# A change to a kernel

A Trainium2 kernel in raw Bass. Each change is traced through the code before it is run; then its result is given, and at the end why.

## The inputs

From the reference program:

~~~python
kernel_name = 'mk_dlrm_tower_d1_rec_r8_f7c4b3'
~~~

The reference program's inputs, by name, type and shape:

~~~text
r_dense_t: float32 [2048, 256]
ids: int32 [2048, 26]
tbl_0: float32 [12500, 64]
tbl_1: float32 [1250, 64]
tbl_2: float32 [125000, 64]
tbl_3: float32 [12500, 64]
tbl_4: float32 [1000, 64]
tbl_5: float32 [12500, 64]
tbl_6: float32 [1000, 64]
tbl_7: float32 [12500, 64]
tbl_8: float32 [125000, 64]
tbl_9: float32 [1000, 64]
tbl_10: float32 [1000, 64]
tbl_11: float32 [1000, 64]
tbl_12: float32 [1000, 64]
tbl_13: float32 [125000, 64]
tbl_14: float32 [12500, 64]
tbl_15: float32 [1250, 64]
tbl_16: float32 [1000, 64]
tbl_17: float32 [1250, 64]
tbl_18: float32 [1250, 64]
tbl_19: float32 [12500, 64]
tbl_20: float32 [12500, 64]
tbl_21: float32 [1000, 64]
tbl_22: float32 [12500, 64]
tbl_23: float32 [1000, 64]
tbl_24: float32 [1250, 64]
tbl_25: float32 [1250, 64]
W_top1: float32 [768, 512]
b_top1: float32 [512]
W_top2: float32 [512, 256]
b_top2: float32 [256]
W_top3: float32 [256, 1]
L0_rec_Wd: float32 [128, 256]
L0_rec_gd: float32 [128]
L0_rec_bd: float32 [128]
L0_rec_Ws: float32 [128, 64]
L0_rec_gs: float32 [128]
L0_rec_bs: float32 [128]
L0_rec_Wsi: float32 [32, 26]
L0_rec_gsi: float32 [32]
L0_rec_bsi: float32 [32]
L0_rec_Wl: float32 [512, 528]
L0_rec_gl: float32 [512]
L0_rec_bl: float32 [512]
~~~

## The kernel

This version passes the check below.

~~~python
from contextlib import ExitStack
import numpy as np
import concourse.bass as bass
from concourse import mybir
F32 = mybir.dt.float32
I32 = mybir.dt.int32
ALU = mybir.AluOpType
ACT = mybir.ActivationFunctionType
AX = mybir.AxisListType
P = 128
B = 2048
NS = 26
D = 64
E = 128
PR = 32
MAXD = 512
KEEP = 384
DD = 256
H1, H2 = 512, 256
EPS = 1e-5
UNIT = 128
NU = B // UNIT
BLK = 64
TILES = BLK * NS // P
COLS = 2 * D
SUP = 256
NSUP = B // SUP
GRP = 16
ZC = PR + 2
C0 = 2
CZ = C0 + ZC
SLOTS = 6
SPAN = ((0, 11, 2, 2), (11, 23, 4, 2), (23, 32, 6, 0))
BASE = (0, 22, 70)
QS = 8
KT1 = (KEEP + DD) // P
EB = 3
DB = 4
GROUPS = ((0, 4), (4, 7), (7, 10), (10, 13))
PIECES = ((0, 2), (2, 4), (4, 6))
HALVES = ((0, 2), (2, 4)), ((4, 6), (6, 7)), ((7, 9), (9, 10)), ((10, 12), (12, 13))
WIDE = 2
TILE = PR * WIDE
ROUNDS = ((0, 4), (4, 8))
NR = len(ROUNDS)
def first_sample(t):
    return P * t // NS
def mix_pieces(h):
    out = []
    for t in range(GRP * NS * h // P, (GRP * NS * (h + 1) - 1) // P + 1):
        lo = max(GRP * h, first_sample(t))
        hi = min(GRP * (h + 1) - 1, (P * t + P - 1) // NS)
        out.append((t, lo, hi - lo + 1))
    return out
TURN_AT, GRAM_AT, SCALE_AT, MIX_AT, PROJ_AT, CHAIN_AT, PROD_AT, ZOUT_AT = 1, 1, 1, 2, 2, 2, 4, 4
XCOL_AT, SUMCOL_AT, MOVE_AT, FLAT_AT, TURNZ_AT, GAINZ_AT = 3, 4, 7, 9, 12, 13
TOP1_AT, TOP2_AT, TOP3_AT = (18, 19, 20), 24, 25
LAST = NSUP - 1
TAIL = 8 * LAST + 7
LAST1_AT, LAST2_AT, LAST3_AT = (TAIL + 7, TAIL + 8), (TAIL + 8, TAIL + 9), (TAIL + 9, TAIL + 10)
RELU1_AT, RELU2_AT = (TAIL + 8, TAIL + 9), (TAIL + 9, TAIL + 10)
STEPS = TAIL + 12
def chunk(s, lag):
    c = s - lag
    return (c // 4, c % 4) if 0 <= c < 4 * NU else None
def unit(s, lag):
    c = s - lag
    return c // 4 if c >= 0 and c % 4 == 0 and c // 4 < NU else None
def sup(s, lag):
    c = s - lag
    return c // 8 if c >= 0 and c % 8 == 0 and c // 8 < NSUP else None
def x_of(s, part):
    if s == part:
        return 0
    i = sup(s, part - 3)
    return i if i else None
def top1_of(s, part):
    if s == TAIL + (4, 4, 5)[part]:
        return LAST - 1
    j = sup(s, TOP1_AT[part])
    return j if j is not None and j < LAST - 1 else None
def top2_of(s):
    if s == TAIL + 6:
        return LAST - 1
    j = sup(s, TOP2_AT)
    return j if j is not None and j < LAST - 1 else None
def top3_of(s):
    if s == TAIL + 7:
        return LAST - 1
    j = sup(s, TOP3_AT)
    return j if j is not None and j < LAST - 1 else None
def col_of(s, lag):
    if s == lag:
        return 0
    u = unit(s, lag - 1)
    return u if u else None
def flat_of(s):
    if s > TAIL:
        return {TAIL + 2: (NU - 2, (0,)), TAIL + 3: (NU - 2, (1, 2)), TAIL + 6: (NU - 1, (0, 1, 2))}.get(s)
    for piece in range(3):
        u = unit(s, FLAT_AT + piece)
        if u is not None:
            return u, (piece,)
    return None
def turn_z_of(s):
    if s > TAIL + 1:
        return {TAIL + 4: NU - 2, TAIL + 7: NU - 1}.get(s)
    return unit(s, TURNZ_AT)
def gains_z_of(s):
    if s > TAIL + 2:
        return {TAIL + 5: NU - 2, TAIL + 8: NU - 1}.get(s)
    return unit(s, GAINZ_AT)
def half_of(s, steps):
    return steps.index(s) if s in steps else None
def dlrm(nc, x_in, out):
    with ExitStack() as ctx:
        def sb(name, shape, dt=F32):
            return ctx.enter_context(nc.sbuf_tensor(name, shape, dt))
        def ps(name):
            return ctx.enter_context(nc.psum_tensor(name, [P, 512], F32))
        def sem(name):
            return ctx.enter_context(nc.semaphore(name))
        ids = sb("ids", [P, NU * 2 * TILES], I32)
        row0 = sb("row0", [P, 2 * TILES], I32)
        eye = sb("eye", [P, P])
        ones = sb("ones", [P, P])
        epsc = sb("epsc", [P, 1])
        wt2 = sb("wt2", [P, E])
        gsb = sb("gsb", [P, E])
        wc2 = sb("wc2", [P, P])
        gram_w = sb("gram_w", [P, P])
        proj = sb("proj", [P, E])
        mixrows = sb("mixrows", [P, TILES, PR])
        mixmask = sb("mixmask", [P, TILES, 6])
        mix_w = sb("mix_w", [P, TILES, 6, PR])
        cvec = sb("cvec", [P, PR])
        biasc = sb("biasc", [P, PR])
        small = sb("small", [P, 24])
        vecs = sb("vecs", [P, 21])
        gscol, gdcol, bdcol, gpcol, bpcol = (vecs[:, c:c + 1] for c in range(5))
        bscol, growcol = vecs[:, 5:6], vecs[:, 20:21]
        glc, blc = vecs[:, 6:9], vecs[:, 9:12]
        b1c, b2c, w3c = vecs[:, 12:16], vecs[:, 16:18], vecs[:, 18:20]
        gq = sb("gq", [P, SLOTS])
        bq = sb("bq", [P, QS])
        wdt = sb("wdt", [P, 2, E])
        wz = sb("wz", [P, SLOTS, MAXD])
        w1 = sb("w1", [P, KT1, H1])
        w2 = sb("w2", [P, 4, H2])
        sel = sb("sel", [P, 4, P])
        emb = sb("emb", [P, EB, TILES, COLS])
        embt = sb("embt", [P, 2, 512])
        prod = sb("prod", [P, TILES, COLS])
        wsib = prod[:, :, :].rearrange("p t c -> p (t c)")[:, 0:PR * NS].rearrange("p (v n) -> p v n", n=NS)
        var = sb("var", [P, 2 * TILES])
        std = sb("std", [P, 2 * TILES])
        us = sb("us", [P, 2, 512])
        tt = sb("tt", [P, 2, UNIT // WIDE, ZC, WIDE])
        sq = sb("sq", [P, 2 * GRP, PR])
        ssum = sb("ssum", [P, 2, 2 * GRP])
        sstd = sb("sstd", [P, 2, 2 * GRP])
        zbig = sb("zbig", [P, 2, WIDE, CZ, 32])
        wfull = sb("wfull", [P, QS, MAXD])
        zs = sb("zs", [P, 4, SLOTS, 32])
        zr = sb("zr", [P, SLOTS, P])
        zt = sb("zt", [P, 3, SUP])
        zt_last = sb("zt_last", [P, 3, SUP])
        h1 = sb("h1", [P, 4, SUP])
        h2 = sb("h2", [P, 2, SUP])
        wx = h1[:, 0:2, :].rearrange("p c b -> p (c b)")
        zn = sb("zn", [P, KEEP])
        part = sb("part", [P, MAXD])
        hst = sb("hst", [P, 6])
        hmv = sb("hmv", [P, 2])
        hstd = sb("hstd", [P, 1])
        hrs = sb("hrs", [P, 1])
        dense = sb("dense", [P, DB, 2, SUP])
        xb = sb("xb", [P, 2, E])
        xs = sb("xs", [P, SUP])
        xsum = sb("xsum", [P, 2, 4, 32])
        xst = sb("xst", [P, 2, 6])
        xmv = sb("xmv", [P, 2, 2])
        xstd = sb("xstd", [P, 2])
        xrs = sb("xrs", [P, 2])
        yrow = sb("yrow", [1, SUP])
        bank_t, bank_g, bank_u = ps("bank_t"), ps("bank_g"), ps("bank_u")
        bank_y = [ps("bank_y0"), ps("bank_y1")]
        bank_z = ps("bank_z")
        bank_h, bank_m = ps("bank_h"), ps("bank_m")
        last_banks = (bank_t, bank_u, bank_y[0], bank_y[1])
        ld_ids, ld_small, ld_late, ld_mlp = sem("ld_ids"), sem("ld_small"), sem("ld_late"), sem("ld_mlp")
        ids_ok = sem("ids_ok")
        emb_in = [[sem(f"emb_in{e}_{c}") for c in range(4)] for e in range(EB)]
        dense_in = [sem(f"dense_in{c}") for c in range(DB)]
        pre_v, pre_p, pre_a = sem("pre_v"), sem("pre_p"), sem("pre_a")
        late_v, late_p, part_ok, ones_ok = sem("late_v"), sem("late_p"), sem("part_ok"), sem("ones_ok")
        turned, embt_ok, grammed, prod_ok = sem("turned"), sem("embt_ok"), sem("grammed"), sem("prod_ok")
        var_ok, vclip_ok, std_ok, rstd_ok, scaled = (
            sem("var_ok"), sem("vclip_ok"), sem("std_ok"), sem("rstd_ok"), sem("scaled"))
        mixed, u_ok, projected = sem("mixed"), sem("u_ok"), sem("projected")
        y_ok, sq_ok, ssum_ok, sstd_ok, srs_ok, t_ok = (
            sem("y_ok"), sem("sq_ok"), sem("ssum_ok"), sem("sstd_ok"), sem("srs_ok"), sem("t_ok"))
        xcol_ok, z_done, zc_ok, sumcol_ok = sem("xcol_ok"), sem("z_done"), sem("zc_ok"), sem("sumcol_ok")
        zs_in, zs_rest, zr_ok = [sem("zs_in0"), sem("zs_in1")], sem("zs_rest"), sem("zr_ok")
        flat_done, hst_ok, hmv_ok, hstd_ok, hrs_ok, zn_ok = (
            sem("flat_done"), sem("hst_ok"), sem("hmv_ok"), sem("hstd_ok"), sem("hrs_ok"), sem("zn_ok"))
        znt_done, zt_ok = sem("znt_done"), sem("zt_ok")
        top1_done, h1_ok = sem("top1_done"), sem("h1_ok")
        last_done = sem("last_done")
        top2_done, h2_ok, top3_done, y_out = sem("top2_done"), sem("h2_ok"), sem("top3_done"), sem("y_out")
        x_done, xst_ok, xmv_ok, xstd_ok, xrs_ok, xn_ok, xt_done, xs_ok, sx_done, sx_ok = (
            sem("x_done"), sem("xst_ok"), sem("xmv_ok"), sem("xstd_ok"), sem("xrs_ok"), sem("xn_ok"),
            sem("xt_done"), sem("xs_ok"), sem("sx_done"), sem("sx_ok"))
        stored = sem("stored")
        N_SMALL = 9
        N_LATE = 6
        def after(eng, s, value):
            if value > 0:
                eng.wait_ge(s, value)
        def rows_from(b, j, part):
            v0, v1, rows, col = SPAN[part]
            low = TILE * (j // WIDE) + j % WIDE + WIDE * v0
            return zbig[low:low + WIDE * (v1 - v0 - 1) + 1:WIDE, b, j % WIDE, col:col + SLOTS * rows, :]
        def rows_to(j, part):
            v0, v1, rows, col = SPAN[part]
            return zs[BASE[part]:BASE[part] + (v1 - v0) * rows, j]
        block = ctx.enter_context(nc.Block())
        @block.gpsimd
        def _(pool):
            pool.wait_ge(ids_ok, 1)
            for u in range(NU):
                e = u % EB
                for c in range(4):
                    after(pool, mixed, 4 * (u - EB) + min(c + 2, 4))
                    after(pool, turned, 4 * u + c - 1)
                    for part, (t0, t1) in enumerate(HALVES[c]):
                        if part == 1:
                            after(pool, z_done, NR * (4 * u + c - 5) + 1)
                        for t in range(t0, t1):
                            for a in range(2):
                                col = 2 * TILES * u + 2 * t + a
                                pool.indirect_dma_start(
                                    emb[:, e, t, D * a:D * a + D], None, x_in["tables"],
                                    bass.IndirectOffsetOnAxis(ap=ids[:, col:col + 1], axis=0),
                                ).then_inc(emb_in[e][c], 16)
            pool.wait_ge(zc_ok, 4 * NR * NU)
            pool.wait_ge(sumcol_ok, NU)
            pool.wait_ge(zr_ok, NU - 1)
            for j in range(2, 4):
                for part in range(3):
                    pool.dma_start(rows_to(j, part), rows_from((NU - 1) % 2, j, part)
                                  ).then_inc(zs_rest, 16)
        @block.sync
        def _(sp):
            def load_dense(i):
                after(sp, top1_done, 2 * (i - DB) + 2)
                sp.dma_start(dense[:, i % DB, :, :], x_in["dense"][:, :, SUP * i:SUP * i + SUP]
                             ).then_inc(dense_in[i % DB], 16)
            sp.dma_start(ids[:, :], x_in["ids"]).then_inc(ld_ids, 16)
            sp.dma_start(row0[:, :], x_in["row0"]).then_inc(ld_ids, 16)
            sp.dma_start(wt2[0:D, :], x_in["wst"]).then_inc(ld_small, 16)
            sp.dma_start(wt2[D:P, :], x_in["wst"]).then_inc(ld_small, 16)
            sp.dma_start(eye[:, :], x_in["eye"]).then_inc(ld_small, 16)
            sp.dma_start(gsb[:, :], x_in["gs"].partition_broadcast(P)).then_inc(ld_small, 16)
            sp.dma_start(vecs[:, :], x_in["vecs"]).then_inc(ld_small, 16)
            sp.dma_start(wdt[:, :, :], x_in["wdt"]).then_inc(ld_small, 16)
            sp.dma_start(mixrows[:, :, :], x_in["mixrows"]).then_inc(ld_small, 16)
            sp.dma_start(mixmask[:, :, :], x_in["mixmask"]).then_inc(ld_small, 16)
            sp.dma_start(wsib, x_in["wsi"].partition_broadcast(P)).then_inc(ld_small, 16)
            load_dense(0)
            sp.dma_start(wfull[:, :, :], x_in["wfull"]).then_inc(ld_late, 16)
            sp.dma_start(bq[:, :], x_in["bq"]).then_inc(ld_late, 16)
            sp.dma_start(wz[:, :, :], x_in["wrows"]).then_inc(ld_late, 16)
            sp.dma_start(gq[:, :], x_in["gq"]).then_inc(ld_late, 16)
            sp.dma_start(wx, x_in["wx"]).then_inc(ld_late, 16)
            sp.dma_start(sel[:, :, :], x_in["sel"]).then_inc(ld_late, 16)
            for i in range(1, DB):
                load_dense(i)
            sp.dma_start(w1[:, :, :], x_in["w1"]).then_inc(ld_mlp, 16)
            sp.dma_start(w2[:, :, :], x_in["w2"]).then_inc(ld_mlp, 16)
            def move_products(u):
                sp.wait_ge(zc_ok, 4 * NR * (u + 1))
                sp.wait_ge(sumcol_ok, u + 1)
                after(sp, zr_ok, u)
                for j in range(4 if u < NU - 1 else 2):
                    for part in range(3):
                        sp.dma_start(rows_to(j, part), rows_from(u % 2, j, part)).then_inc(zs_in[u % 2], 16)
            for s in range(STEPS):
                u = unit(s, MOVE_AT)
                if u is not None:
                    move_products(u)
                i = sup(s, TOP2_AT)
                if i is not None and i + DB < NSUP:
                    load_dense(i + DB)
            sp.wait_ge(stored, 16 * NSUP)
        @block.tensor
        def _(pe):
            pe.wait_ge(pre_v, 3)
            pe.transpose(bank_t[:, 0:P], wt2[:, :], eye[:, :]).then_inc(pre_p, 1)
            pe.wait_ge(pre_a, 1)
            pe.matmul(bank_u[:, 0:D], wc2[:, :], wc2[:, 0:D], start=True, stop=True).then_inc(pre_p, 1)
            pe.wait_ge(pre_a, 3)
            def turn(u, k):
                e, (t0, t1) = u % EB, GROUPS[k]
                pe.wait_ge(emb_in[e][k], 16 * 2 * (t1 - t0) * (u // EB + 1))
                after(pe, embt_ok, 4 * u + k)
                after(pe, zc_ok, NR * (4 * u + k - 4) + 1)
                for t in range(t0, t1):
                    mm = pe.transpose(bank_t[:, P * (t - t0):P * (t - t0) + P], emb[:, e, t, :], eye[:, :])
                mm.then_inc(turned, 1)
            def gram(u, k):
                t0, t1 = GROUPS[k]
                pe.wait_ge(embt_ok, 4 * u + k + 1)
                after(pe, scaled, 4 * u + k)
                for t in range(t0, t1):
                    o = P * (t - t0)
                    mm = pe.matmul(bank_g[:, o:o + P], embt[:, k % 2, o:o + P], gram_w[:, :],
                                   start=True, stop=True)
                mm.then_inc(grammed, 1)
            def mix(u, h):
                e = u % EB
                pieces = mix_pieces(h)
                if u == 0 and h == 0:
                    pe.wait_ge(pre_v, 9)
                pe.wait_ge(scaled, 4 * u + h + 1)
                after(pe, u_ok, 4 * u + h)
                after(pe, zc_ok, NR * (4 * u + h - 2))
                for c, (t, lo, cnt) in enumerate(pieces):
                    o = PR * (lo - GRP * h)
                    w0 = PR * (lo - first_sample(t))
                    mm = pe.matmul(
                        bank_u[:, o:o + PR * cnt], emb[:, e, t, :],
                        mix_w[:, t, :, :].rearrange("p s v -> p (s v)")[:, w0:w0 + PR * cnt],
                        start=(c == 0), stop=(c == len(pieces) - 1), skip_group_check=True)
                mm.then_inc(mixed, 1)
            def project(u, h):
                pe.wait_ge(u_ok, 4 * u + h + 1)
                after(pe, y_ok, 2 * (4 * u + h))
                for a in range(2):
                    q = slice(D * a, D * a + D)
                    mm = pe.matmul(bank_y[a][:, :], proj[q, :], us[q, h % 2, :], start=True, stop=True)
                mm.then_inc(projected, 1)
            def products(u, h, i):
                if i == 0:
                    pe.wait_ge(t_ok, 4 * u + h + 1)
                    pe.wait_ge(xcol_ok, u + 1)
                after(pe, zc_ok, NR * (4 * u + h))
                o_bank = (bank_t, bank_u)[i]
                g0, g1 = ROUNDS[i]
                for g in range(g0, g1):
                    for q in range(4 // WIDE):
                        o = ZC * WIDE * (g - g0)
                        some = tt[:, u % 2, 4 // WIDE * (8 * h + g) + q, :, :].rearrange("p c w -> p (c w)")
                        mm = pe.matmul(o_bank[TILE * q:TILE * q + TILE, o:o + ZC * WIDE],
                                       some[:, C0 * WIDE:ZC * WIDE], some, start=True, stop=True)
                mm.then_inc(z_done, 1)
            def flat(u, piece):
                s0, s1 = PIECES[piece]
                if piece == 0:
                    pe.wait_ge(zr_ok, u + 1)
                    after(pe, zt_ok, u)
                    if u == 0:
                        pe.wait_ge(late_v, 7)
                for s in range(s0, s1):
                    mm = pe.matmul(bank_h[:, :], zr[:, s, :], wz[:, s, :],
                                   start=(s == 0), stop=(s == SLOTS - 1))
                if s1 == SLOTS:
                    mm.then_inc(flat_done, 1)
            def turn_z(u):
                pe.wait_ge(zn_ok, u + 1)
                for c in range(3):
                    mm = pe.transpose(bank_h[:, P * c:P * c + P], zn[:, P * c:P * c + P], eye[:, :])
                mm.then_inc(znt_done, 1)
            def top1(j, piece):
                if piece == 0:
                    pe.wait_ge(zt_ok, 2 * j + 2)
                    pe.wait_ge(sx_ok, min(j + 3, NSUP))
                    after(pe, y_out, j)
                    if j == 0:
                        pe.wait_ge(ld_mlp, 32)
                if piece == 2:
                    pe.wait_ge(h1_ok, 2 * j + 1)
                for c in ((0,), (1,), (2, 3))[piece]:
                    for t in (3, 4, 0, 1, 2):
                        rhs = zt[:, t, :] if t < 3 else dense[:, j % DB, t - 3, :]
                        mm = pe.matmul(bank_m[:, SUP * (c % 2):SUP * (c % 2) + SUP],
                                       w1[:, t, P * c:P * c + P], rhs, start=(t == 3), stop=(t == 2))
                if piece > 0:
                    mm.then_inc(top1_done, 1)
            def open_last():
                pe.wait_ge(y_ok, 8 * NU)
                pe.wait_ge(zc_ok, 4 * NR * NU)
                for c in range(4):
                    for t in (3, 4):
                        pe.matmul(last_banks[c][:, 0:UNIT], w1[:, t, P * c:P * c + P],
                                  dense[:, LAST % DB, t - 3, UNIT:2 * UNIT], start=(t == 3), stop=False)
            def last1(a):
                cols = slice(UNIT * a, UNIT * a + UNIT)
                pe.wait_ge(zt_ok, NU - 1 + a)
                if a == 0:
                    pe.wait_ge(scaled, 4 * NU)
                for c in range(4):
                    if a == 0:
                        o, first = bank_g[:, UNIT * c:UNIT * c + UNIT], (3, 4)
                    else:
                        o, first = last_banks[c][:, 0:UNIT], ()
                    for t in first + (0, 1, 2):
                        rhs = zt_last[:, t, cols] if t < 3 else dense[:, LAST % DB, t - 3, cols]
                        mm = pe.matmul(o, w1[:, t, P * c:P * c + P], rhs, start=(t == 3), stop=(t == 2))
                    if a == 1:
                        mm.then_inc(last_done, 1)
                if a == 0:
                    mm.then_inc(top1_done, 1)
            def last2(a):
                cols = slice(UNIT * a, UNIT * a + UNIT)
                pe.wait_ge(h1_ok, 2 * LAST + 1 + a)
                o = bank_h if a else bank_m
                if a == 0:
                    pe.wait_ge(y_out, LAST)
                else:
                    pe.wait_ge(zt_ok, NU)
                for c in range(2):
                    for t in range(4):
                        mm = pe.matmul(o[:, UNIT * c:UNIT * c + UNIT], w2[:, t, P * c:P * c + P],
                                       h1[:, t, cols], start=(t == 0), stop=(t == 3))
                mm.then_inc(top2_done, 1)
            def last3(a):
                cols = slice(UNIT * a, UNIT * a + UNIT)
                pe.wait_ge(h2_ok, LAST + 1 + a)
                pe.wait_ge(t_ok, 4 * NU)
                pe.wait_ge(zc_ok, 4 * NR * NU)
                for c in range(2):
                    mm = pe.matmul(bank_z[0:1, cols], w3c[:, c:c + 1], h2[:, c, cols],
                                   start=(c == 0), stop=(c == 1))
                mm.then_inc(top3_done, 1)
            def top2(j):
                pe.wait_ge(h1_ok, 2 * j + 2)
                pe.wait_ge(sx_ok, min(j + 4, NSUP))
                after(pe, y_out, j)
                for c in range(2):
                    for t in range(4):
                        mm = pe.matmul(bank_m[:, SUP * c:SUP * c + SUP], w2[:, t, P * c:P * c + P],
                                       h1[:, t, :], start=(t == 0), stop=(t == 3))
                mm.then_inc(top2_done, 1)
            def top3(j):
                pe.wait_ge(h2_ok, j + 1)
                for c in range(2):
                    mm = pe.matmul(bank_m[0:1, 0:SUP], w3c[:, c:c + 1], h2[:, c, :],
                                   start=(c == 0), stop=(c == 1))
                mm.then_inc(top3_done, 1)
            def dense_x(i):
                pe.wait_ge(dense_in[i % DB], 16 * (i // DB + 1))
                after(pe, sx_ok, i)
                after(pe, h1_ok, 2 * (i - 2))
                for a in range(2):
                    for c in range(2):
                        mm = pe.matmul(bank_m[:, E * a:E * a + E], dense[:, i % DB, c, P * a:P * a + P],
                                       wdt[:, c, :], start=(c == 0), stop=(c == 1))
                mm.then_inc(x_done, 1)
            def turn_x(i):
                pe.wait_ge(xn_ok, 2 * i + 2)
                for a in range(2):
                    mm = pe.transpose(bank_m[:, P * a:P * a + P], xb[:, a, :], eye[:, :])
                mm.then_inc(xt_done, 1)
            def sum_x(i):
                pe.wait_ge(xs_ok, i + 1)
                pe.matmul(bank_m[:, SUP:2 * SUP], ones[:, :], xs[:, :], start=True, stop=True
                          ).then_inc(sx_done, 1)
            def late(s):
                if s == 4:
                    pe.wait_ge(late_v, 2)
                    pe.matmul(bank_h[:, :], sel[:, 0, :], part[:, :], start=True, stop=True).then_inc(late_p, 1)
                if s == 5:
                    pe.wait_ge(late_v, 4)
                    pe.matmul(bank_h[:, :], sel[:, 1, :], part[:, :], start=True, stop=True).then_inc(late_p, 1)
                if s == 6:
                    pe.wait_ge(late_v, 5)
                    pe.matmul(bank_h[:, :], sel[:, 2, :], part[:, :], start=True, stop=True).then_inc(late_p, 1)
                if s == 7:
                    pe.wait_ge(late_v, 6)
                    pe.matmul(bank_h[:, :], sel[:, 3, :], wx, start=True, stop=True).then_inc(late_p, 1)
            for s in range(STEPS):
                c = chunk(s, TURN_AT)
                if c:
                    turn(*c)
                c = chunk(s, MIX_AT)
                if c:
                    mix(*c)
                c = chunk(s, GRAM_AT)
                if c:
                    gram(*c)
                c = chunk(s, PROJ_AT)
                if c:
                    project(*c)
                pd = chunk(s, PROD_AT)
                if pd and s >= TAIL:
                    products(*pd, 0)
                    products(*pd, 1)
                for piece in range(3):
                    j = top1_of(s, piece)
                    if j is not None:
                        top1(j, piece)
                uf = flat_of(s)
                if uf:
                    for piece in uf[1]:
                        flat(uf[0], piece)
                j = top2_of(s)
                if j is not None:
                    top2(j)
                if pd and s < TAIL:
                    products(*pd, 0)
                    products(*pd, 1)
                if s == TAIL + 6:
                    open_last()
                i = x_of(s, 0)
                if i is not None:
                    dense_x(i)
                i = x_of(s, 1)
                if i is not None:
                    turn_x(i)
                i = x_of(s, 2)
                if i is not None:
                    sum_x(i)
                u = turn_z_of(s)
                if u is not None:
                    turn_z(u)
                j = top3_of(s)
                if j is not None:
                    top3(j)
                a = half_of(s, LAST1_AT)
                if a is not None:
                    last1(a)
                a = half_of(s, LAST2_AT)
                if a is not None:
                    last2(a)
                a = half_of(s, LAST3_AT)
                if a is not None:
                    last3(a)
                late(s)
        @block.scalar
        def _(act):
            A = nc.scalar.activation
            act.wait_ge(pre_p, 1)
            act.copy(wc2[:, :], bank_t[:, 0:P]).then_inc(pre_a, 1)
            act.wait_ge(pre_p, 2)
            act.wait_ge(ones_ok, 1)
            act.mul(gram_w[0:D, 0:D], bank_u[0:D, 0:D], 1.0 / E).then_inc(pre_a, 1)
            act.mul(gram_w[D:P, D:P], bank_u[D:P, 0:D], 1.0 / E).then_inc(pre_a, 1)
            def rows_out(u, k):
                act.wait_ge(turned, 4 * u + k + 1)
                after(act, grammed, 4 * u + k - 1)
                w = P * (GROUPS[k][1] - GROUPS[k][0])
                act.copy(embt[:, k % 2, 0:w], bank_t[:, 0:w]).then_inc(embt_ok, 1)
            def root_e(u, k):
                act.wait_ge(vclip_ok, 4 * u + k + 1)
                c = slice(2 * GROUPS[k][0], 2 * GROUPS[k][1])
                A(std[:, c], var[:, c], ACT.Sqrt).then_inc(std_ok, 1)
            def mixed_out(u, h):
                act.wait_ge(mixed, 4 * u + h + 1)
                after(act, projected, 4 * u + h - 1)
                act.copy(us[:, h % 2, :], bank_u[:, :]).then_inc(u_ok, 1)
            def squares(u, h, a):
                act.wait_ge(y_ok, 2 * (4 * u + h) + a + 1)
                if a == 0:
                    after(act, ssum_ok, 4 * u + h)
                n = GRP // WIDE
                q0 = n * (2 * h + a)
                A(sq[:, GRP * a:GRP * a + GRP, :].rearrange("p (q w) v -> p q v w", w=WIDE),
                  tt[:, u % 2, q0:q0 + n, C0:ZC, :], ACT.Square).then_inc(sq_ok, 1)
            def root_s(u, h):
                act.wait_ge(ssum_ok, 4 * u + h + 1)
                A(sstd[:, h % 2, :], ssum[:, h % 2, :], ACT.Sqrt, bias=epsc[:, 0:1], scale=1.0 / PR
                  ).then_inc(sstd_ok, 1)
            def products_out(u, h, i):
                act.wait_ge(z_done, NR * (4 * u + h) + i + 1)
                if h == 0 and i == 0:
                    after(act, zs_in[u % 2], 12 * 16 * (u // 2))
                g0, g1 = ROUNDS[i]
                act.copy(zbig[:, u % 2, :, C0:CZ, 8 * h + g0:8 * h + g1],
                         (bank_t, bank_u)[i][:, 0:ZC * WIDE * (g1 - g0)].rearrange("p (g c w) -> p w c g", c=ZC, w=WIDE)
                         ).then_inc(zc_ok, 1)
            def z_rows(u):
                if u < NU - 1:
                    act.wait_ge(zs_in[u % 2], 12 * 16 * (u // 2 + 1))
                else:
                    act.wait_ge(zs_in[u % 2], 12 * 16 * (u // 2) + 6 * 16)
                    act.wait_ge(zs_rest, 6 * 16)
                after(act, flat_done, u)
                act.copy(zr[:, :, :].rearrange("p s (j g) -> p s j g", j=4),
                         zs[:, :, :, :].rearrange("p j s g -> p s j g")).then_inc(zr_ok, 1)
            def xcol(u):
                act.wait_ge(xs_ok, u // 2 + 1)
                after(act, z_done, 4 * NR * (u - 1))
                act.copy(tt[:, u % 2, :, 0, :],
                         xs[:, UNIT * (u % 2):UNIT * (u % 2) + UNIT].rearrange("p (q w) -> p q w", w=WIDE)
                         ).then_inc(xcol_ok, 1)
            def place_sum_x(u):
                act.wait_ge(sx_ok, u // 2 + 1)
                after(act, zs_in[u % 2], 12 * 16 * (u // 2))
                for q in range(4 // WIDE):
                    rows = slice(TILE * q, TILE * q + TILE)
                    ins = act.copy(zbig[rows, u % 2, :, 0, :], xsum[rows, u % 2, WIDE * q:WIDE * q + WIDE, :])
                ins.then_inc(sumcol_ok, 1)
            def root_x(i):
                act.wait_ge(xmv_ok, i + 1)
                A(xstd[:, :], xmv[:, :, 1], ACT.Sqrt, bias=epsc[:, 0:1]).then_inc(xstd_ok, 1)
            def gains_x(i):
                act.wait_ge(xt_done, i + 1)
                after(act, sx_done, i)
                after(act, xcol_ok, 2 * i)
                A(xs[:, :].rearrange("p (a g j) -> p a j g", a=2, j=4),
                  bank_m[:, 0:SUP].rearrange("p (a j g) -> p a j g", a=2, j=4),
                  ACT.Identity, scale=gdcol, bias=bdcol).then_inc(xs_ok, 1)
            def sum_x_out(i):
                act.wait_ge(sx_done, i + 1)
                after(act, sumcol_ok, 2 * i)
                act.copy(xsum[:, :, :, :], bank_m[:, SUP:2 * SUP].rearrange("p (a g j) -> p a j g", a=2, j=4)
                         ).then_inc(sx_ok, 1)
            def root_h(u):
                act.wait_ge(hmv_ok, u + 1)
                A(hstd[:, :], hmv[:, 1:2], ACT.Sqrt, bias=epsc[:, 0:1]).then_inc(hstd_ok, 1)
            def gains_z(u):
                act.wait_ge(znt_done, u + 1)
                if u % 2 == 0 and u < NU - 2:
                    after(act, top1_done, u)
                to = zt if u < NU - 2 else zt_last
                for c in range(3):
                    ins = A(to[:, c, P * (u % 2):P * (u % 2) + P], bank_h[:, P * c:P * c + P], ACT.Identity,
                            scale=glc[:, c:c + 1], bias=blc[:, c:c + 1])
                ins.then_inc(zt_ok, 1)
            def relu1(j, pair):
                act.wait_ge(top1_done, 2 * j + pair + 1)
                if pair == 0:
                    after(act, top2_done, j)
                for c in (2 * pair, 2 * pair + 1):
                    ins = A(h1[:, c, :], bank_m[:, SUP * (c % 2):SUP * (c % 2) + SUP],
                            ACT.Relu, bias=b1c[:, c:c + 1])
                ins.then_inc(h1_ok, 1)
            def last_relu1(a):
                cols = slice(UNIT * a, UNIT * a + UNIT)
                if a == 0:
                    act.wait_ge(top1_done, 2 * LAST + 1)
                    act.wait_ge(top2_done, LAST)
                for c in range(4):
                    if a == 1:
                        act.wait_ge(last_done, c + 1)
                    o = last_banks[c][:, 0:UNIT] if a else bank_g[:, UNIT * c:UNIT * c + UNIT]
                    ins = A(h1[:, c, cols], o, ACT.Relu, bias=b1c[:, c:c + 1])
                ins.then_inc(h1_ok, 1)
            def last_relu2(a):
                cols = slice(UNIT * a, UNIT * a + UNIT)
                act.wait_ge(top2_done, LAST + 1 + a)
                act.wait_ge(top3_done, LAST)
                o = bank_h if a else bank_m
                for c in range(2):
                    ins = A(h2[:, c, cols], o[:, UNIT * c:UNIT * c + UNIT], ACT.Relu, bias=b2c[:, c:c + 1])
                ins.then_inc(h2_ok, 1)
            def last_store():
                act.wait_ge(top3_done, LAST + 2)
                act.wait_ge(stored, 16 * LAST)
                act.copy(yrow[:, :], bank_z[0:1, 0:SUP]).then_inc(y_out, 1)
                act.wait_ge(y_out, LAST + 1)
                act.dma_start(out[:, SUP * LAST:SUP * LAST + SUP], yrow[:, :]).then_inc(stored, 16)
            def relu2(j):
                act.wait_ge(top2_done, j + 1)
                after(act, top3_done, j)
                for c in range(2):
                    ins = A(h2[:, c, :], bank_m[:, SUP * c:SUP * c + SUP], ACT.Relu,
                            bias=b2c[:, c:c + 1])
                ins.then_inc(h2_ok, 1)
            def store_y(j):
                act.wait_ge(top3_done, j + 1)
                after(act, stored, 16 * j)
                act.copy(yrow[:, :], bank_m[0:1, 0:SUP]).then_inc(y_out, 1)
                act.wait_ge(y_out, j + 1)
                act.dma_start(out[:, SUP * j:SUP * j + SUP], yrow[:, :]).then_inc(stored, 16)
            for s in range(STEPS):
                c = chunk(s, GRAM_AT)
                if c:
                    rows_out(*c)
                c = chunk(s, PROJ_AT)
                if c:
                    mixed_out(*c)
                c = chunk(s - 1, CHAIN_AT)
                if c:
                    root_s(*c)
                u = unit(s - 2, MOVE_AT)
                if u is not None:
                    z_rows(u)
                u = gains_z_of(s)
                if u is not None and u != NU - 2:
                    gains_z(u)
                j = top1_of(s, 2)
                if j is not None:
                    relu1(j, 0)
                j = top1_of(s - 1, 2)
                if j is not None:
                    relu1(j, 1)
                j = top2_of(s - 1)
                if j is not None:
                    relu2(j)
                j = top3_of(s - 1)
                if j is not None:
                    store_y(j)
                a = half_of(s, RELU1_AT)
                if a is not None:
                    last_relu1(a)
                a = half_of(s, RELU2_AT)
                if a is not None:
                    last_relu2(a)
                if s == TAIL + 11:
                    last_store()
                i = x_of(s - 1, 1)
                if i is not None:
                    gains_x(i)
                i = x_of(s - 1, 2)
                if i is not None:
                    sum_x_out(i)
                u = turn_z_of(s)
                if u is not None:
                    root_h(u)
                i = x_of(s, 1)
                if i is not None:
                    root_x(i)
                pj, se, pd = chunk(s, CHAIN_AT), chunk(s, SCALE_AT), chunk(s, ZOUT_AT)
                if se:
                    root_e(*se)
                if pd and s >= TAIL:
                    products_out(*pd, 0)
                    products_out(*pd, 1)
                if pj:
                    squares(*pj, 0)
                    squares(*pj, 1)
                if pd and s < TAIL:
                    products_out(*pd, 0)
                    products_out(*pd, 1)
                u = col_of(s, XCOL_AT)
                if u is not None:
                    xcol(u)
                u = col_of(s, SUMCOL_AT)
                if u is not None:
                    place_sum_x(u)
                if gains_z_of(s) == NU - 2:
                    gains_z(NU - 2)
        @block.vector
        def _(dve):
            TT = dve.tensor_tensor
            dve.memset(epsc[:, :], EPS)
            dve.memset(ones[:, :], 1.0)
            dve.memset(gram_w[:, :], 0.0)
            dve.memset(zs[:, :, :, :], 0.0)
            dve.memset(zbig[:, :, :, 1, :], 1.0)
            dve.memset(tt[:, :, :, 1, :], 1.0).then_inc(ones_ok, 1)
            dve.wait_ge(ld_ids, 32)
            drawn = ids[:, :].rearrange("p (u c) -> p u c", c=2 * TILES)
            TT(drawn, drawn,
               row0[:, :].unsqueeze(1).broadcast_to([P, NU, 2 * TILES]), ALU.add).then_inc(ids_ok, 1)
            dve.wait_ge(ld_small, 16 * N_SMALL)
            dve.wait_ge(ones_ok, 1)
            dve.tensor_reduce(small[:, 0:1], wt2[:, :], AX.X, ALU.add).then_inc(pre_v, 1)
            dve.wait_ge(pre_v, 1)
            dve.tensor_scalar(small[:, 1:2], small[:, 0:1], 1.0 / E, None, ALU.mult).then_inc(pre_v, 1)
            dve.wait_ge(pre_v, 2)
            dve.tensor_scalar(wt2[:, :], wt2[:, :], small[:, 1:2], None, ALU.subtract).then_inc(pre_v, 1)
            dve.wait_ge(pre_v, 3)
            TT(proj[:, :], wt2[:, :], gsb[:, :], ALU.mult)
            dve.tensor_reduce(small[:, 2:2 + TILES], mixrows[:, :, :], AX.X, ALU.add).then_inc(pre_v, 1)
            dve.tensor_reduce(cvec[:, :], wsib, AX.X, ALU.add).then_inc(pre_v, 1)
            dve.wait_ge(pre_v, 5)
            dve.scalar_tensor_tensor(out=mixrows[:, :, :],
                                     in0=small[:, 2:2 + TILES].unsqueeze(2).broadcast_to([P, TILES, PR]),
                                     scalar=-1.0 / PR, in1=mixrows[:, :, :], op0=ALU.mult, op1=ALU.add
                                     ).then_inc(pre_v, 1)
            dve.tensor_reduce(small[:, 16:17], cvec[:, :], AX.X, ALU.add).then_inc(pre_v, 1)
            dve.wait_ge(pre_v, 7)
            dve.scalar_tensor_tensor(out=biasc[:, :], in0=small[:, 16:17].broadcast_to([P, PR]),
                                     scalar=-1.0 / PR, in1=cvec[:, :], op0=ALU.mult, op1=ALU.add
                                     ).then_inc(pre_v, 1)
            for s in range(6):
                ins = TT(mix_w[:, :, s, :], mixrows[:, :, :],
                         mixmask[:, :, s:s + 1].broadcast_to([P, TILES, PR]), ALU.mult)
            ins.then_inc(pre_v, 1)
            dve.wait_ge(pre_v, 9)
            dve.tensor_scalar(biasc[:, :], biasc[:, :], bscol, None, ALU.mult).then_inc(pre_v, 1)
            def late(s):
                if s == 3:
                    dve.wait_ge(ld_late, 16 * N_LATE)
                    dve.tensor_scalar(part[:, :], wfull[:, 0, :], bq[:, 0:1], None, ALU.mult).then_inc(part_ok, 1)
                    for q in range(1, QS):
                        dve.wait_ge(part_ok, q)
                        dve.scalar_tensor_tensor(out=part[:, :], in0=wfull[:, q, :], scalar=bq[:, q:q + 1],
                                                 in1=part[:, :], op0=ALU.mult, op1=ALU.add).then_inc(part_ok, 1)
                    dve.wait_ge(part_ok, QS)
                    dve.tensor_scalar(small[:, 18:19], bpcol, E / 2.0, None, ALU.mult).then_inc(late_v, 1)
                    dve.tensor_scalar(sel[:, 0:2, :], sel[:, 0:2, :], gpcol, None, ALU.mult)
                    dve.tensor_scalar(sel[:, 3, :], sel[:, 3, :], bpcol, None, ALU.mult)
                    dve.tensor_scalar(gq[:, :], gq[:, :], growcol, None, ALU.mult).then_inc(late_v, 1)
                if s == 4:
                    dve.wait_ge(late_v, 2)
                    dve.tensor_scalar(sel[:, 2, :], sel[:, 2, :], small[:, 18:19], None, ALU.mult)
                    for q in range(SLOTS):
                        ins = dve.tensor_scalar(wz[:, q, :], wz[:, q, :], gq[:, q:q + 1], None, ALU.mult)
                    ins.then_inc(late_v, 1)
                if s in (5, 6, 7, 8):
                    q = (3, 1, 1, 0)[s - 5]
                    dve.wait_ge(late_v, s - 2)
                    dve.wait_ge(late_p, s - 4)
                    TT(wz[:, q, :], wz[:, q, :], bank_h[:, :], ALU.add).then_inc(late_v, 1)
            def times_e(u, k):
                t0, t1 = GROUPS[k]
                dve.wait_ge(grammed, 4 * u + k + 1)
                TT(prod[:, t0:t1, :].rearrange("p t c -> p (t c)"), bank_g[:, 0:COLS * (t1 - t0)],
                   emb[:, u % EB, t0:t1, :].rearrange("p t c -> p (t c)"), ALU.mult).then_inc(prod_ok, 1)
            def reduce_e(u, k):
                t0, t1 = GROUPS[k]
                c = slice(2 * t0, 2 * t1)
                dve.wait_ge(prod_ok, 4 * u + k + 1)
                dve.tensor_reduce(var[:, c], prod[:, t0:t1, :].rearrange("p t (a d) -> p (t a) d", a=2), AX.X,
                                  ALU.add).then_inc(var_ok, 1)
                dve.wait_ge(var_ok, 4 * u + k + 1)
                dve.tensor_scalar(var[:, c], var[:, c], 0.0, EPS, ALU.max, ALU.add).then_inc(vclip_ok, 1)
            def scale_e(u, k):
                t0, t1 = GROUPS[k]
                dve.wait_ge(std_ok, 4 * u + k + 1)
                rstd = bank_g[:, 0:2 * (t1 - t0)]
                dve.reciprocal(rstd, std[:, 2 * t0:2 * t1]).then_inc(rstd_ok, 1)
                dve.wait_ge(rstd_ok, 4 * u + k + 1)
                rows = emb[:, u % EB, t0:t1, :].rearrange("p t (a d) -> p (t a) d", a=2)
                TT(rows, rows, rstd.unsqueeze(2).broadcast_to([P, 2 * (t1 - t0), D]), ALU.mult
                   ).then_inc(scaled, 1)
            def add_bias(u, h):
                dve.wait_ge(projected, 4 * u + h + 1)
                if h == 0:
                    after(dve, z_done, 4 * NR * (u - 1))
                if u == 0 and h == 0:
                    dve.wait_ge(pre_v, 10)
                n = GRP // WIDE
                for a in range(2):
                    q0 = n * (2 * h + a)
                    TT(tt[:, u % 2, q0:q0 + n, C0:ZC, :],
                       bank_y[a][:, :].rearrange("p (q w v) -> p q v w", w=WIDE, v=PR),
                       biasc[:, :].unsqueeze(1).unsqueeze(3).broadcast_to([P, n, PR, WIDE]), ALU.add
                       ).then_inc(y_ok, 1)
            def sum_s(u, h):
                dve.wait_ge(sq_ok, 2 * (4 * u + h) + 2)
                dve.tensor_reduce(ssum[:, h % 2, :], sq[:, :, :], AX.X, ALU.add).then_inc(ssum_ok, 1)
            def scale_t(u, h):
                dve.wait_ge(sstd_ok, 4 * u + h + 1)
                srs = bank_z[:, 512 - 2 * GRP:512]
                dve.reciprocal(srs, sstd[:, h % 2, :]).then_inc(srs_ok, 1)
                dve.wait_ge(srs_ok, 4 * u + h + 1)
                n = 2 * GRP // WIDE
                y = tt[:, u % 2, n * h:n * h + n, C0:ZC, :]
                TT(y, y, srs.rearrange("p (q w) -> p q w", w=WIDE).unsqueeze(2).broadcast_to([P, n, PR, WIDE]),
                   ALU.mult).then_inc(t_ok, 1)
            def stats_x(i):
                dve.wait_ge(x_done, i + 1)
                for a in range(2):
                    ins = dve.bn_stats(xst[:, a, :], bank_m[:, E * a:E * a + E])
                ins.then_inc(xst_ok, 1)
                dve.wait_ge(xst_ok, i + 1)
                for a in range(2):
                    ins = dve.bn_aggr(xmv[:, a, :], xst[:, a, :])
                ins.then_inc(xmv_ok, 1)
            def norm_x(i):
                dve.wait_ge(xstd_ok, i + 1)
                dve.reciprocal(xrs[:, :], xstd[:, :]).then_inc(xrs_ok, 1)
                dve.wait_ge(xrs_ok, i + 1)
                after(dve, xt_done, i)
                for a in range(2):
                    dve.tensor_scalar(xb[:, a, :], bank_m[:, E * a:E * a + E], xmv[:, a, 0:1], xrs[:, a:a + 1],
                                      ALU.subtract, ALU.mult).then_inc(xn_ok, 1)
            def stats_h(u):
                dve.wait_ge(flat_done, u + 1)
                dve.bn_stats(hst[:, :], bank_h[:, :]).then_inc(hst_ok, 1)
                dve.wait_ge(hst_ok, u + 1)
                dve.bn_aggr(hmv[:, :], hst[:, :]).then_inc(hmv_ok, 1)
            def norm_h(u):
                dve.wait_ge(hstd_ok, u + 1)
                dve.reciprocal(hrs[:, :], hstd[:, :]).then_inc(hrs_ok, 1)
                dve.wait_ge(hrs_ok, u + 1)
                after(dve, znt_done, u)
                dve.tensor_scalar(zn[:, :], bank_h[:, 0:KEEP], hmv[:, 0:1], hrs[:, :],
                                  ALU.subtract, ALU.mult).then_inc(zn_ok, 1)
            for s in range(STEPS):
                c = chunk(s - 2, CHAIN_AT)
                if c:
                    scale_t(*c)
                c = chunk(s - 1, CHAIN_AT)
                if c:
                    sum_s(*c)
                late(s)
                u = turn_z_of(s)
                if u is not None:
                    stats_h(u)
                i = x_of(s, 1)
                if i is not None:
                    stats_x(i)
                pj, se = chunk(s, CHAIN_AT), chunk(s, SCALE_AT)
                if se:
                    times_e(*se)
                    reduce_e(*se)
                if u is not None:
                    norm_h(u)
                if i is not None:
                    norm_x(i)
                if pj:
                    add_bias(*pj)
                if se:
                    scale_e(*se)
def order():
    g, j = np.divmod(np.arange(UNIT), 4)
    return (UNIT * np.arange(NU)[:, None] + 32 * j + g).reshape(-1)
def kernel(**inputs):
    import concourse.bacc as bacc
    from concourse.bass_utils import run_bass_kernel_spmd
    g = {k: np.asarray(v) for k, v in inputs.items()}
    tables = [g[f"tbl_{f}"] for f in range(NS)]
    at = order()
    by_unit = g["ids"][at].reshape(NU, 4, 2, GRP, NS).transpose(0, 2, 1, 3, 4)
    row = np.arange(BLK * NS).reshape(TILES, P).T
    starts = np.concatenate([[0], np.cumsum([t.shape[0] for t in tables])[:-1]]).astype(np.int32)
    first = np.array([first_sample(t) for t in range(TILES)])
    p, q = np.meshgrid(np.arange(PR), np.arange(PR), indexing="ij")
    hi, lo = np.maximum(p, q) + 1, np.minimum(p, q) + 1
    wl = np.concatenate([g["L0_rec_Wl"], np.zeros((MAXD, 1), np.float32)], axis=1).T
    pair = np.where(p == q, wl.shape[0] - 1, hi * (hi - 1) // 2 + lo)
    wfull = wl[pair].reshape(PR, 4, QS, MAXD).transpose(1, 0, 2, 3).reshape(P, QS, MAXD)
    vec = np.concatenate([np.repeat(np.arange(v0, v1), rows) for v0, v1, rows, _ in SPAN])
    run = np.concatenate([np.tile(np.arange(rows), v1 - v0) for v0, v1, rows, _ in SPAN])
    col0 = np.concatenate([np.full((v1 - v0) * rows, c) for v0, v1, rows, c in SPAN])
    spare = P - len(vec)
    vec, run, col0 = (np.concatenate([a, np.full(spare, x)])[:, None] for a, x in ((vec, 0), (run, 0), (col0, 99)))
    col = col0 + SLOTS * run + np.arange(SLOTS)[None, :]
    other = np.clip(col - 4, 0, PR - 1)
    mixed = (col >= 4) & (col - 4 < vec)
    none = wl.shape[0] - 1
    of_x = np.arange(PR) * (np.arange(PR) + 1) // 2
    wrows = wl[np.where(mixed, pair[vec, other], np.where(col == 2, of_x[vec], none))]
    gq = np.where(mixed, g["L0_rec_gsi"][other], np.float32(1.0))
    wx = np.zeros((P, MAXD), np.float32)
    wx[0:PR] = wl[of_x]
    sel = np.zeros((P, 4, P), np.float32)
    for v in range(PR):
        part = [v0 <= v < v1 for v0, v1, _, _ in SPAN].index(True)
        sel[v::PR, 0 if part == 2 else 1, BASE[part] + (v - SPAN[part][0]) * SPAN[part][2]] = 1.0
        sel[v::PR, 2, BASE[2]] = 1.0
        sel[v, 3, BASE[2]] = 1.0
    dense_t = g["r_dense_t"].T
    w1 = g["W_top1"]
    w1 = np.concatenate([w1[0:KEEP], w1[MAXD:MAXD + DD]], axis=0)
    def tiles_of(w):
        return w.reshape(w.shape[0] // P, P, w.shape[1]).transpose(1, 0, 2)
    def cols(v, n):
        return v.reshape(n, P).T
    def four(v):
        return np.tile(v, 4)[:, None]
    def by_quadrant(v):
        return np.repeat(v.reshape(4, QS), PR, axis=0)
    vecs = [g["L0_rec_gs"][:, None], g["L0_rec_gd"][:, None], g["L0_rec_bd"][:, None],
            four(g["L0_rec_gsi"]), four(g["L0_rec_bsi"]), g["L0_rec_bs"][:, None],
            cols(g["L0_rec_gl"][0:KEEP], 3), cols(g["L0_rec_bl"][0:KEEP], 3),
            cols(g["b_top1"], 4), cols(g["b_top2"], 2), cols(g["W_top3"][:, 0], 2),
            g["L0_rec_gsi"][vec[:, 0]][:, None]]
    arrays = {
        "tables": np.concatenate(tables, axis=0),
        "ids": by_unit.reshape(NU, 2, TILES, P).transpose(3, 0, 2, 1).reshape(P, NU * 2 * TILES),
        "row0": np.repeat(starts[row % NS], 2, axis=1),
        "eye": np.eye(P, dtype=np.float32),
        "wst": g["L0_rec_Ws"].T,
        "gs": g["L0_rec_gs"],
        "vecs": np.concatenate(vecs, axis=1),
        "wdt": tiles_of(g["L0_rec_Wd"].T),
        "mixrows": g["L0_rec_Wsi"].T[row % NS],
        "mixmask": (row // NS - first[None, :])[:, :, None] == np.arange(6),
        "wsi": g["L0_rec_Wsi"],
        "wfull": wfull,
        "wrows": wrows,
        "wx": wx,
        "gq": gq,
        "bq": by_quadrant(g["L0_rec_bsi"]),
        "sel": sel,
        "w1": tiles_of(w1),
        "w2": tiles_of(g["W_top2"]),
        "dense": tiles_of(dense_t),
    }
    arrays["mixmask"] = arrays["mixmask"].astype(np.float32)
    nc = bacc.Bacc("TRN2", target_bir_lowering=False, num_devices=1)
    aps, feed = {}, {}
    for name, a in arrays.items():
        a = np.ascontiguousarray(a)
        feed[f"in_{name}"] = a
        aps[name] = nc.dram_tensor(f"in_{name}", a.shape, mybir.dt.from_np(a.dtype), kind="ExternalInput").ap()
    out = nc.dram_tensor("out_y", (1, B), F32, kind="ExternalOutput").ap()
    dlrm(nc, aps, out)
    res = run_bass_kernel_spmd(nc, [feed], core_ids=[0])
    return res.results[0]["out_y"].reshape(B, 1)
~~~

## The check

Each version is built for the chip and then run in the instruction-level simulator with its race detector on. The run must end, and the outputs must be finite and agree with the reference within bounds. A version can fail by a data race, a semaphore race, a deadlock, NaN or inf, wrong values, a read of memory that it has not written, or a refusal by the build. The simulator fills memory that was never written with NaN and refuses most reads of bytes that still belong to an earlier tile.

## Change 1, to the kernel above

~~~diff
--- before.py
+++ after.py
@@ -41,7 +41,7 @@
 HALVES = ((0, 2), (2, 4)), ((4, 6), (6, 7)), ((7, 9), (9, 10)), ((10, 12), (12, 13))
 WIDE = 2
 TILE = PR * WIDE
-ROUNDS = ((0, 4), (4, 8))
+ROUNDS = ((0, 1), (1, 8))
 NR = len(ROUNDS)
 def first_sample(t):
     return P * t // NS
@@ -304,7 +304,6 @@
                 e, (t0, t1) = u % EB, GROUPS[k]
                 pe.wait_ge(emb_in[e][k], 16 * 2 * (t1 - t0) * (u // EB + 1))
                 after(pe, embt_ok, 4 * u + k)
-                after(pe, zc_ok, NR * (4 * u + k - 4) + 1)
                 for t in range(t0, t1):
                     mm = pe.transpose(bank_t[:, P * (t - t0):P * (t - t0) + P], emb[:, e, t, :], eye[:, :])
                 mm.then_inc(turned, 1)
@@ -324,7 +323,7 @@
                     pe.wait_ge(pre_v, 9)
                 pe.wait_ge(scaled, 4 * u + h + 1)
                 after(pe, u_ok, 4 * u + h)
-                after(pe, zc_ok, NR * (4 * u + h - 2))
+                after(pe, zc_ok, NR * (4 * u + h - 3) + 1)
                 for c, (t, lo, cnt) in enumerate(pieces):
                     o = PR * (lo - GRP * h)
                     w0 = PR * (lo - first_sample(t))
@@ -345,7 +344,7 @@
                     pe.wait_ge(t_ok, 4 * u + h + 1)
                     pe.wait_ge(xcol_ok, u + 1)
                 after(pe, zc_ok, NR * (4 * u + h))
-                o_bank = (bank_t, bank_u)[i]
+                o_bank = (bank_u, bank_z)[i]
                 g0, g1 = ROUNDS[i]
                 for g in range(g0, g1):
                     for q in range(4 // WIDE):
@@ -577,7 +576,7 @@
                     after(act, zs_in[u % 2], 12 * 16 * (u // 2))
                 g0, g1 = ROUNDS[i]
                 act.copy(zbig[:, u % 2, :, C0:CZ, 8 * h + g0:8 * h + g1],
-                         (bank_t, bank_u)[i][:, 0:ZC * WIDE * (g1 - g0)].rearrange("p (g c w) -> p w c g", c=ZC, w=WIDE)
+                         (bank_u, bank_z)[i][:, 0:ZC * WIDE * (g1 - g0)].rearrange("p (g c w) -> p w c g", c=ZC, w=WIDE)
                          ).then_inc(zc_ok, 1)
             def z_rows(u):
                 if u < NU - 1:
~~~

### Trace

1. The diff, hunk by hunk.
- `ROUNDS` becomes `((0, 1), (1, 8))`, and `NR` stays 2. It sets group counts and PSUM widths.
- `turn` loses its `zc_ok` wait; bank_t.
- `mix` waits `zc_ok` at `NR*(4u+h-3)+1` instead of `NR*(4u+h-2)`; bank_u.
- `products` writes `(bank_u, bank_z)[i]` instead of `(bank_t, bank_u)[i]`.
- `products_out` reads the same new pair.

2. Widths. One group takes `ZC * WIDE` = 34*2 = 68 columns. Round 0 uses 0..67 of bank_u. Round 1 uses 7*68 = 476, columns 0..475 of bank_z. A bank holds 512 fp32, so both fit. The zbig slices 8h..8h+1 and 8h+1..8h+8 still cover all eight groups per chunk. PSUM output from TensorE and a ScalarE read of it are legal.

3. Is the wait removed from `turn` still needed? Products no longer touch bank_t. Its remaining reader in the loop is `rows_out`, and `after(pe, embt_ok, 4 * u + k)` covers every earlier one. `open_last` comes after all turns and waits on `zc_ok` and `y_ok`. Closed.

4. Does `mix` protect bank_u? Let c = 4u+h. `mix(c)` is in PE step c+2; the latest product before it is chunk c-3, in step c+1. Only its round 0 lies in bank_u, whose copy raises `zc_ok` to 2(c-3)+1, exactly the new value. For c=2 the value is -1 and no wait is needed; for c=3 it is 1; for c=63 it is 121. Closed.

5. Does `products(c, i=0)` overwrite a mix not yet copied? In step c+4 the earlier mix is c+2, and `project(c+2)` waits `u_ok` c+3, after `mixed_out(c+2)` read bank_u. In the tail the last mix was likewise copied before its project. Closed.

6. Does the weaker `mix` wait make a cycle? The count it needs is lower than before, from an ACT copy in step c+1, behind squares(c-1), which needs project(c-1) in PE step c+1. All of that precedes `mix(c)` in PE step c+2. Closed.

7. Who else uses bank_z? `scale_t` does: `srs = bank_z[:, 512 - 2 * GRP:512]`, columns 480..511, written by `dve.reciprocal` and read by the following TT. The bytes are disjoint from 0..475. However, the Trainium skill (PSUM page) states that two engines at one bank and quadrant collide even at disjoint columns, reads and writes alike, so guarding must be by bank.

8. Is `scale_t(c+1)` ordered after `products(c, 1)`? Its wait is `sstd_ok` >= c+2. `root_s(c+1)` is in ACT step c+4, ahead of `products_out(c)` in that step. It depends on `ssum_ok`, from squares(c+1) one ACT step earlier. Neither gives an order behind products(c).

9. Earlier DVE work in step c+4 could carry the order. `times_e(c+3)` needs gram(c+3), and `add_bias(c+2)` needs project(c+2); PE issues both before products(c) in step c+4. `scale_e(c+3)` needs `root_e(c+3)`, which ACT issues before products_out(c) while s < TAIL. The `z_done` wait in `add_bias` fires only at h==0, with `4 * NR * (u - 1)`, about a unit behind.

10. Concrete trip, c=8 (s=12). `products(8, 1)` starts once `t_ok` reaches 9. DVE goes on through sum_s(9), times_e(11), add_bias(10), scale_e(11), then at s=13 `scale_t(9)` writes bank_z. No wait there needs `z_done` 18 or `zc_ok` 18. Thus a TensorE write to bank_z and a VectorE write/read of it are unordered. The reverse direction, scale_t(8) to products(8), is covered by `t_ok`.

11. The ACT copy is exposed as well. `products_out(8, 1)` reads bank_z after both squares(10) and round 0. squares(10) is released by add_bias(10), after which DVE needs only scale_e(11) before `scale_t(9)`. An actual overlap on all four quadrants is likely, not merely possible.

12. Does the code otherwise treat bank_z as guarded by bank? `last3` writes columns 0..255 and waits `t_ok` 4*NU, which could serve only against srs at 480..511. It also waits for the final `zc_ok`, so it is safe against the new products.

13. Weighing: steps 3 to 6 close, and values would be right if accesses never met. The fault is bank_z shared by PE products, ACT copies and DVE reciprocals with no semaphore between chunk c's products and chunk c+1's srs. The missing order recurs through the steady loop. The remaining doubt is whether disjoint columns are reported. Forecast: a PSUM bank conflict reported as a data race.

Verdict before the run: it fails with a data race (chance of passing: 22 in 100).

### Result

The version failed with a data race.

~~~text
PsumBankConflict: PSUM bank conflict (core 0): DVE WRITE(bank_z) and the earlier PE WRITE(bank_z) both use PSUM bank 5, partitions 0-31, and nothing orders them: the earlier instruction is PE instruction #68 and engine DVE is only synchronized with PE instructions through #53.
Prior Instruction I-1852 :  PE Matmult out=[dt.float32@bank_z_set+408:[[512, 64], [1, 68]]] in=[dt.float32@tt_set+952:[[8704, 128], [1, 68]], dt.float32@tt_set+956:[[8704, 128], [1, 64]]] start_tensor_calc=True stop_tensor_calc=True tile_size=(128, 64) tile_position=(0, 0) 
Current Instruction I-6866 : DVE Reciprocal wait:S[sstd_ok]>=2 out=[dt.float32@bank_z_set+480:[[512, 128], [1, 32]]] in=[dt.float32@sstd_set+32:[[64, 128], [1, 32]]]  update:S[srs_ok]++1
~~~

## Trying a fix

Steps 7 to 9 found this fault. The message's PE Matmult at `bank_z` offset 408 is group 7 of chunk 0 (6*68), and the DVE Reciprocal at 480, waiting `sstd_ok` >= 2, is `scale_t` of chunk 1. A repair must take `srs` out of that bank; overwriting its own `sstd` half needs no new wait.

~~~diff
--- before.py
+++ after.py
@@ -846,5 +846,5 @@
             def scale_t(u, h):
                 dve.wait_ge(sstd_ok, 4 * u + h + 1)
-                srs = bank_z[:, 512 - 2 * GRP:512]
+                srs = sstd[:, h % 2, :]
                 dve.reciprocal(srs, sstd[:, h % 2, :]).then_inc(srs_ok, 1)
                 dve.wait_ge(srs_ok, 4 * u + h + 1)
~~~

DVE leaves `bank_z`, so only products, their copies and the late `last3` use it, ordered by `z_done` and `zc_ok`. The new risk is reuse of `sstd`: `root_s(c+2)` waits for `sum_s(c+2)`, which DVE issues after `scale_t(c)`, and `srs_ok` still orders the in-place reciprocal before its reader. No memory is added. A fault hidden in the new `bank_u` schedule is the remaining doubt, though its waits recount correctly. Chance of passing: 90 in 100.

The patched version passed the check.

The pass confirms that moving `srs` out of PSUM cures the fault; the patched version was not run on a chip. No wait is added and every hunk of the change is kept. The forecast's "only products, their copies and the late `last3` use it" is false: `last_store` also reads `bank_z[0:1, 0:SUP]`, after waiting for `top3_done`. The fix text's "A repair must take `srs` out of that bank" is too strong: a wait in `scale_t` for `zc_ok` at `NR * (4 * u + h)` would put the reciprocal behind the earlier chunk's products and copies (not run). A separate SBUF tensor for `srs` would be another mend.

## Why change 1 failed

The rule that decides the case is the PSUM page's: two engines must be kept apart by bank and quadrant, not by address. In the passing kernel the products used `bank_t` and `bank_u`, while `bank_z` held only `srs` until `last3`, which waits for the final `t_ok`.

A chip would be harmed if the accesses overlap in time (not run): the page says such a collision raises an error and mostly drops the VectorE write.

The trace in hindsight. The forecast was right. Steps 7 to 10 decided it. The message shows the pair at c = 0, earlier than the traced c = 8.

One false detail is in step 6: "an ACT copy in step c+1, behind squares(c-1)". For c = 62 and 63, steps 63 and 64 have s >= TAIL, so `products_out` is issued ahead of `squares`; its no-cycle finding stands. Step 3 calls `rows_out` the remaining reader of `bank_t` in the loop, but `last_relu1(1)` reads it too; that read comes after `open_last`, behind `last_done`, so the finding stands.

The doubt in step 13 about disjoint columns is settled: they are reported. The ACT read in step 11 is a real second unordered access, not named by the message; the patched version lacks it, since `srs` has left PSUM.

To carry over. When a change moves matmul output into another PSUM bank, list every engine that touches any column of that bank and find an order, by a wait or a chain of waits, between each two accesses of different engines that share a quadrant, because disjoint columns of one bank and quadrant still conflict.
